# A change to a kernel

A Trainium2 kernel in raw Bass. Each change is traced through the code before it is run; then its result is given, and at the end why.

## The inputs

From the reference program:

~~~python
kernel_name = 'mk_flamingo_gated_d1_seqx_r4_3d1105'
~~~

The reference program's inputs, by name, type and shape:

~~~text
x: float32 [2, 512, 1024]
ctx_4096: float32 [2, 1024, 1024]
g_xattn: float32 [1]
g_ffn: float32 [1]
L0_xattn_x1_scale: float32 [1]
L0_xattn_x1_zp: float32 [1]
L0_xattn_x2_scale: float32 [1]
L0_xattn_x2_zp: float32 [1]
L0_ffn_W_gate: float32 [1024, 8]
L0_ffn_b_gate: float32 [8]
L0_ffn_W_e: float32 [8, 1024, 1024]
L0_ffn_b_e: float32 [8, 1024]
~~~

## The kernel

This version passes the check below. Parts that the changes do not touch are left out, as marked.

~~~python
import concourse.bass as bass
from concourse import mybir
from contextlib import ExitStack
def flamingo_gated_moe(nc, x, ctx_kv, g_xattn, g_ffn, x1_scale, x1_zp, x2_scale, x2_zp,
                       W_gate, b_gate, W_e, b_e, out):
    f32, f32r, bf16, f16 = mybir.dt.float32, mybir.dt.float32r, mybir.dt.bfloat16, mybir.dt.float16
    i32, u32, u8 = mybir.dt.int32, mybir.dt.uint32, mybir.dt.uint8
    ALU, ACT = mybir.AluOpType, mybir.ActivationFunctionType
    AX = mybir.AxisListType
    P = 128
    B, S, D = x.shape
    E = W_e.shape[0]
    KT = D // P
    NT = B * S // P
    TPB = S // P
    HB = D // 512
    TOPK = 2
    MAX_SLOTS = (TOPK * NT * P - E) // P + E
    SPE = B * S // P
    NS = MAX_SLOTS + 4
# ... lines 21 to 23 left out
    NCH = 4
    CK = KT // NCH
    CW = WSZ // NCH
    NLO = NCH - 1
# ... lines 28 to 31 left out
    w_t = W_e.rearrange("e (k p) h -> p e k h", p=P)
# ... lines 33 to 35 left out
    with ctx:
        def sb(name, shape, dt):
            return ctx.enter_context(nc.sbuf_tensor(name, shape, dt))
        def sem(name):
            return ctx.enter_context(nc.semaphore(name))
        KB = 1024
# ... lines 42 to 45 left out
        WHI, WLO, STG, YT, GB, RES, BIA = 0, 64 * KB, 128 * KB, 160 * KB, 176 * KB, 184 * KB, 192 * KB
        w_hi = at("w_hi", [P, 2 * WSZ], f32r, WHI)
        w_lo = at("w_lo", [P, 2 * WSZ], f32r, WLO)
        stage = at("stage", [P, KT, D], f32, STG)
# ... lines 50 to 53 left out
        bias = at("bias", [P, 2 * D], f32, BIA)
# ... lines 55 to 58 left out
        yT = [at(f"yT{q}", [P, KT, P], f32, YT + 4 * KB * q) for q in range(2)]
# ... lines 60 to 67 left out
        before = at("before", [P, P], bf16, YT + 8 * KB + 256)
        iota_f = at("iota_f", [P, 32], f32, YT + 8 * KB + 512)
        wg = at("wg", [P, KT, E], f32, YT + 10 * KB)
# ... lines 71 to 74 left out
        R = at("R", [P, NT * E, SPE], f16, WLO + 37 * KB)
# ... lines 76 to 81 left out
        INV1, INV2, D1, D2, C1, C1D1, C1D2, C1KDD, C2, TX, TF, TMP = range(12)
        def dv(c):
            return drv[:, c:c + 1]
# ... lines 85 to 89 left out
        rsum = sb("rsum", [P, NT], f32)
# ... lines 91 to 104 left out
        tokens = sb("tokens", [P, 2, E * SPE], f32)
        svi = sb("svi", [P, NS], u8)
        tab = sb("tab", [P, 4 * NS + E + 1], i32)
        EXPERT, WOFF, NXT, COL, BAS = 0, NS, 2 * NS, 3 * NS, 4 * NS
        idx = sb("idx", [P, (E + 1) * SPE], u32)
# ... lines 110 to 112 left out
        ps = [ctx.enter_context(nc.psum_tensor(f"ps{i}", [P, HB * 512], f32)) for i in range(2)]
        ps_q = ctx.enter_context(nc.psum_tensor("ps_q", [P, KT, P], bf16))
        ps_y = ctx.enter_context(nc.psum_tensor("ps_y", [P, KT, P], f32))
        ps_s = ctx.enter_context(nc.psum_tensor("ps_s", [P, 512], f32))
        RS_C, GT_C, CU_C = 0, NT, NT + NT * E
        s_par = sem("scales_landed")
        s_gpar = sem("gates_landed")
        s_wg = sem("gate_landed")
        s_x = [sem(f"x_landed{i}") for i in range(NT)]
        s_ctx = [sem(f"ctx_landed{i}") for i in range(CB)]
        s_w = [sem(f"w_landed{c}") for c in range(NCH)]
        s_bias = [sem(f"bias_landed{q}") for q in range(2)]
# ... lines 125 to 133 left out
        s_xq = sem("x_quantised")
        s_q1 = sem("q1_ready")
        s_qt = sem("q1T_in_psum")
        s_qe = sem("q1T_ready")
# ... lines 138 to 144 stand in the diff
        s_xn = sem("x_new_ready")
        s_y = sem("y_ready")
        s_oa = sem("x_new_with_rowsum")
        s_rs = sem("rowsums_ready")
# ... lines 149 to 151 left out
        s_ye = sem("yT_ready")
# ... lines 153 to 157 left out
        s_idx_ps = sem("indices_in_psum")
        s_idx = sem("indices_ready")
        s_col = sem("columns_ready")
        s_tab = sem("schedule_ready")
        s_hi = sem("w_hi_done")
        s_lo = sem("w_lo_done")
        s_lop = sem("w_lo_last_done")
        s_pool = sem("pool_step")
        s_g = [sem(f"gathered{q}") for q in range(2)]
# ... lines 167 to 171 left out
        s_post = sem("slot_result_ready")
# ... lines 173 to 183 left out
        def entry(eng, field, slot, hi, lo=0):
            return eng.value_load(tab[0:1, bass.ds(slot + field, 1)], min_val=lo, max_val=hi)
        def settle(eng):
            eng.sem_inc(s_settled, 1)
        @block.sync
        def _(sp):
            def load_ctx(k):
                if k >= CB:
                    sp.wait_ge(s_uc, k - CB + 1)
                sp.dma_start(stage[:, k % CB, :], ctx_t[k]).then_inc(s_ctx[k % CB], 16)
            def load_x(i):
# ... lines 195 to 209 stand in the diff
                sp.dma_start(out_t[i], xt[:, i, :]).then_inc(s_oi, 16)
            sp.wait_ge(s_uc, B * KT)
            for c in range(NLO):
                sp.dma_start(stage[:, CK * c:CK * (c + 1), :], w_t[:, 0, CK * c:CK * (c + 1), :]).then_inc(s_w[c], 16)
            for e in range(2):
                sp.dma_start(bias[:, e * D:(e + 1) * D], b_e[e].partition_broadcast(P)).then_inc(s_bias[e], 16)
            for i in range(TPB):
# ... lines 217 to 244 stand in the diff
            pool.memset(ident_b[:, :], 0.0)
            pool.memset(ident_f[:, :], 0.0)
            pool.memset(ones_b[:, :], 1.0)
            pool.memset(before[:, :], 1.0)
# ... lines 249 to 251 left out
            pool.memset(idx[:, E * SPE:], 0)
# ... lines 253 to 264 left out
                               base=0, pattern=[[1, E + 1], [-1, E]], channel_multiplier=0).then_inc(s_const, 1)
            pool.sem_inc(s_resf, 2)
            def centre_ctx(k):
                pool.wait_ge(s_uc, k + 1)
                pool.tensor_scalar(q2[:, k, :], u8c[:, k % 2, :], 1.0, -QMID, ALU.mult, ALU.add).then_inc(s_q2, 1)
            def add_corr(i):
                pool.wait_ge(s_corr, i // TPB + 1)
                if i in (0, TPB):
# ... lines 273 to 278 stand in the diff
                pool.wait_ge(s_xq, i - TPB + 1)
                pool.wait_ge(s_qt, i - 1)
                pool.tensor_scalar(q1[:, i % 2, :], u8x[:, i % 2, :], 1.0, -QMID, ALU.mult, ALU.add).then_inc(s_q1, 1)
            def split_lo0(c):
                pool.wait_ge(s_hi, c + 1)
                if c == NCH // 2:
                    pool.wait_ge(s_att, NT + B)
                pool.tensor_tensor(w_lo[:, c * CW:(c + 1) * CW], stage[:, CK * c:CK * (c + 1), :].rearrange("p k h -> p (k h)"),
                                   w_hi[:, c * CW:(c + 1) * CW].bitcast(f32), ALU.subtract
                                   ).then_inc(s_lo if c < NLO else s_lop, 1)
# ... lines 289 to 323 stand in the diff
                pool.indirect_dma_start(out=y_rows[q][:, :], out_offset=None, in_=y_dram[:, :],
# ... lines 325 to 336 stand in the diff
                                   w_hi[:, dst].bitcast(f32), ALU.subtract).then_inc(s_lop, 1)
            pool.wait_ge(s_tp, 1)
            gather(2, 0, 3)
            def step(slot, q, turn):
                pool.wait_ge(s_tp, slot + 2)
                gather(slot + 3, 1 - q, slot * 2 + 4)
                nxt = entry(pool, NXT, slot, E - 1)
                with pool.If(nxt > 0):
                    split_lo_last(nxt * NCH + NCH, bass.ds((nxt & 1) * WSZ + NLO * CW, CW))
                col = entry(pool, COL, slot, E * SPE - 1)
                pool.tensor_copy(sidx[:, q:q + 1], idx[:, bass.ds(col, 1)]).then_inc(s_pool, 1)
                pool.wait_ge(s_pool, slot * 2 + 5)
                pool.wait_ge(s_post, slot + 1)
                settle(pool)
                pool.indirect_dma_start(out=out_rows[:, :],
                                        out_offset=bass.IndirectOffsetOnAxis(ap=sidx[:, q:q + 1], axis=0),
                                        in_=res[q][:, :], in_offset=None, compute_op=ALU.add).then_inc(s_sc, 16)
                pool.wait_ge(s_sc, slot * 16 + 16)
                pool.sem_inc(s_resf, 1)
# ... lines 356 to 358 left out
            pool.wait_ge(s_g[0], ((n + 4) >> 1) * 16)
            pool.wait_ge(s_g[1], ((n + 3) >> 1) * 16)
        @block.scalar
        def _(act):
            for c, src in enumerate((x2_scale, x2_zp, g_xattn, g_ffn)):
                act.dma_start(par[:, c + 2:c + 3], src.partition_broadcast(P)).then_inc(s_par if c < 2 else s_gpar, 16)
            act.dma_start(bg[:, :], b_gate.partition_broadcast(P)).then_inc(s_gpar, 16)
            def quantise_ctx(k):
                act.wait_ge(s_ctx[k % CB], 16 * (k // CB + 1))
                if k >= 2:
                    act.wait_ge(s_q2, k - 1)
                act.activation(u8c[:, k % 2, :], stage[:, k % CB, :], ACT.Identity, scale=dv(INV2),
                               bias=par[:, 3:4]).then_inc(s_uc, 1)
            def std(which, i, n, count):
                act.wait_ge(s_var[which], count)
                act.activation(lnv[:, which, STD, i:i + n], mv[:, which, i:i + n, 1], ACT.Sqrt,
                               bias=eps[:, :]).then_inc(s_std[which], 1)
            def keep_q1T(i):
                act.wait_ge(s_qt, i + 1)
                act.activation(q1T[:, i, :, :], ps_q[:, :, :], ACT.Copy).then_inc(s_qe, 1)
            def make_corr(b):
                act.wait_ge(s_att, b * (TPB + 1) + 1)
                act.activation(corr[:, b, :], ps[(b * (TPB + 1)) % 2][:, :], ACT.Identity, scale=dv(C1D1),
                               bias=dv(C1KDD)).then_inc(s_corr, 1)
            def normalise(i):
                act.wait_ge(s_ab[1], i + 1)
                if i >= 2:
                    act.wait_ge(s_ys[i % 2], 16 * (i // 2))
                    act.wait_ge(s_yt, i - 1)
                act.activation(y[i % 2][:, :], xt[:, i, :], ACT.Identity, scale=lnv[:, 1, AA, i:i + 1],
                               bias=lnv[:, 1, BB, i:i + 1]).then_inc(s_y, 1)
                act.wait_ge(s_y, i + 1)
                act.dma_start(y_t[i], y[i % 2][:, :]).then_inc(s_ys[i % 2], 16)
# ... lines 392 to 398 stand in the diff
                act.activation(w_hi[:, c * CW:(c + 1) * CW], stage[:, CK * c:CK * (c + 1), :].rearrange("p k h -> p (k h)"),
                               ACT.Copy).then_inc(s_hi, 1)
            def quantise_x(i):
                act.wait_ge(s_ab[0], i // 2 + 1)
                if i < TPB + 2:
                    act.wait_ge(s_q1, TPB)
                else:
                    act.wait_ge(s_q1, i - 1)
                act.activation(u8x[:, i % 2, :], xt[:, i, :], ACT.Identity, scale=lnv[:, 0, AA, i:i + 1],
                               bias=lnv[:, 0, BB, i:i + 1]).then_inc(s_xq, 1)
            act.wait_ge(s_inv, 1)
            quantise_ctx(0)
            act.wait_ge(s_gpar, 16 * 3)
# ... lines 412 to 458 stand in the diff
            act.wait_ge(s_tp, 1)
            evacuate_hi(0, 0)
            act.wait_ge(s_oi, 16 * NT)
            def step(slot, q, turn):
                act.wait_ge(s_tp, slot + 2)
                act.wait_ge(s_mm, slot + 1)
                evacuate_hi(slot + 1, 1 - q)
                nxt = entry(act, NXT, slot, E - 1)
                with act.If(nxt > 0):
                    dst = act.snap((nxt & 1) * WSZ)
                    for c in range(NCH):
                        act.wait_ge(s_w[c], nxt * 16 + 16)
                        act.activation(w_hi[:, bass.ds(dst + c * CW, CW)],
                                       stage[:, CK * c:CK * (c + 1), :].rearrange("p k h -> p (k h)"),
                                       ACT.Copy).then_inc(s_hi, 1)
# ... lines 474 to 476 left out
        def _(dve):
            n_steps = [0]
            def link(ins):
                n_steps[0] += 1
                ins.then_inc(s_v, 1)
                dve.wait_ge(s_v, n_steps[0])
            dve.sem_inc(s_free, 2)
# ... lines 484 to 487 left out
            dve.tensor_scalar(dv(D2), par[:, 3:4], -1.0, QMID, ALU.mult, ALU.add).then_inc(s_inv, 1)
            dve.wait_ge(s_inv, 1)
            dve.wait_ge(s_const, 1)
            def derive():
                dve.wait_ge(s_tanh, 1)
                link(dve.tensor_scalar(dv(C1), dv(TX), par[:, 0:1], par[:, 2:3], ALU.mult, ALU.mult))
                dve.tensor_scalar(dv(C2), dv(TF), 1.0 / TOPK, None, ALU.mult)
                dve.tensor_scalar(dv(C1D1), dv(C1), dv(D1), None, ALU.mult)
                link(dve.tensor_scalar(dv(C1D2), dv(C1), dv(D2), None, ALU.mult))
                dve.tensor_scalar(dv(C1KDD), dv(C1D1), dv(D2), float(D), ALU.mult, ALU.mult).then_inc(s_drv, 1)
                dve.wait_ge(s_drv, 1)
            def stats(which, i, n_ready):
                for h in range(HB):
                    last = dve.bn_stats(st[:, which, h, :], xt[:, i, h * 512:(h + 1) * 512])
                link(last)
                last = dve.bn_aggr(mv[:, which, i, :], st[:, which, :, :].rearrange("p a b -> p (a b)"))
                if n_ready:
                    last.then_inc(s_var[which], 1)
                    dve.wait_ge(s_var[which], n_ready)
                else:
                    link(last)
            def scales(which, i, n, count):
                v = lambda c: lnv[:, which, c, i:i + n]
                mean, var = mv[:, which, i:i + n, 0], mv[:, which, i:i + n, 1]
                dve.wait_ge(s_std[which], count)
                link(dve.reciprocal(v(RST), v(STD)))
                link(dve.scalar_tensor_tensor(v(T1), var, eps[:, :], v(RST), ALU.add, ALU.mult))
                link(dve.scalar_tensor_tensor(v(T2), v(T1), -0.5, v(RST), ALU.mult, ALU.mult))
                if which == 0:
                    link(dve.scalar_tensor_tensor(v(T1), v(T2), 1.5, v(RST), ALU.add, ALU.mult))
                    link(dve.tensor_scalar(v(AA), v(T1), dv(INV1), None, ALU.mult))
                    link(dve.scalar_tensor_tensor(v(T2), mean, -1.0, v(AA), ALU.mult, ALU.mult))
                    last = dve.tensor_scalar(v(BB), v(T2), par[:, 1:2], None, ALU.add)
                else:
                    link(dve.scalar_tensor_tensor(v(AA), v(T2), 1.5, v(RST), ALU.add, ALU.mult))
                    last = dve.scalar_tensor_tensor(v(BB), mean, -1.0, v(AA), ALU.mult, ALU.mult)
                last.then_inc(s_ab[which], 1)
                dve.wait_ge(s_ab[which], count)
            def quantise_x(i):
                link(dve.tensor_scalar(u8x[:, i % 2, :], xt[:, i, :], lnv[:, 0, AA, i:i + 1], lnv[:, 0, BB, i:i + 1],
                                       ALU.mult, ALU.add))
                if i >= 2:
                    dve.wait_ge(s_qt, i - 1)
                dve.tensor_scalar(q1[:, i % 2, :], u8x[:, i % 2, :], 1.0, -QMID, ALU.mult, ALU.add).then_inc(s_q1, 1)
            def x_new(i):
                dve.wait_ge(s_att, i + 2 + i // TPB)
                dve.wait_ge(s_xc, i + 1)
# ... lines 535 to 550 stand in the diff
                link(dve.tensor_tensor(pw[:, 1], other, own, ALU.is_equal))
                dve.tensor_tensor(pw[:, 0], other, own, ALU.is_gt)
                link(dve.tensor_tensor(pw[:, 2], pw[:, 1], first, ALU.mult))
                link(dve.tensor_tensor(pw[:, 3], pw[:, 2], pw[:, 0], ALU.add))
                link(dve.tensor_reduce(rank[:, :, :], pw[:, 3], axis=AX.X, op=ALU.add))
                dve.tensor_scalar(sel[:, r, :], rank[:, :, :], float(TOPK), None, ALU.is_lt).then_inc(s_sel, 1)
                dve.wait_ge(s_sel, b + 1)
                link(dve.tensor_scalar(flip[:, :, :], sel[:, r, :], -2.0, 1.0, ALU.mult, ALU.add))
                dve.tensor_tensor(sgn[:, r, :], flip[:, :, :], tok1[:, r].unsqueeze(2).to_broadcast([P, TPB, E]), ALU.mult)
                link(dve.scalar_tensor_tensor(nback[:, :, :], rank[:, :, :], float(TOPK),
                                              back[:, r].unsqueeze(2).to_broadcast([P, TPB, E]), ALU.is_ge, ALU.mult))
            def positions(b):
# ... lines 563 to 566 left out
                if b == 0:
                    dve.sem_inc(s_sread, 1)
# ... lines 569 to 574 left out
            def slot_matrix(b):
                r = slice(b * TPB * E, (b + 1) * TPB * E)
                rows = slice(b * TPB, (b + 1) * TPB)
                per_slot = lambda a: a[:, rows, :].rearrange("p i e -> p (i e)").unsqueeze(2).to_broadcast([P, TPB * E, SPE])
                link(dve.tensor_tensor(cmp[:, r, :], per_slot(pH),
                                       iota_f[:, 0:SPE].unsqueeze(1).to_broadcast([P, TPB * E, SPE]), ALU.is_equal))
                dve.tensor_tensor(R[:, r, :], cmp[:, r, :], per_slot(sgn), ALU.mult).then_inc(s_R, 1)
# ... lines 582 to 621 stand in the diff
            count, base_, rest = cnt[:, 0, :], cnt[:, 1, :], cnt[:, 2, :]
# ... lines 623 to 628 stand in the diff
            link(dve.tensor_reduce(base_[:, 0:E + 1], tri9[:, :, :], axis=AX.X, op=ALU.add))
            slot_no = iota_f[:, 0:NS].unsqueeze(2).to_broadcast([P, NS, E - 1])
            ends = base_[:, 1:E].unsqueeze(1).to_broadcast([P, NS, E - 1])
            starts = base_[:, 0:E - 1].unsqueeze(1).to_broadcast([P, NS, E - 1])
            per_expert = lambda a: a.unsqueeze(1).to_broadcast([P, NS, E - 1])
            link(dve.tensor_tensor(sc[:, 0], slot_no, ends, ALU.is_ge))
            dve.tensor_reduce(sv[:, 0, :], sc[:, 0], axis=AX.X, op=ALU.add)
# ... lines 636 to 646 stand in the diff
            dve.tensor_copy(tab[:, NXT:NXT + NS], sv[:, 4, :])
            dve.tensor_scalar(weight[:, :], tokens[:, 0, :], 0.0, dv(C2), ALU.is_lt, ALU.mult)
            link(dve.tensor_scalar(svi[:, :], sv[:, 0, :], 0.5, -0.25, ALU.mult, ALU.add))
            link(dve.tensor_copy(sv[:, 2, :], svi[:, :]))
            link(dve.scalar_tensor_tensor(sv[:, 3, :], sv[:, 2, :], -2.0, sv[:, 0, :], ALU.mult, ALU.add))
            dve.tensor_copy(tab[:, EXPERT:EXPERT + NS], sv[:, 0, :])
            dve.tensor_scalar(tab[:, WOFF:WOFF + NS], sv[:, 3, :], float(WSZ), None, ALU.mult)
            dve.tensor_copy(tab[:, BAS:BAS + E + 1], base_[:, 0:E + 1]).then_inc(s_tab, 1)
            dve.wait_ge(s_idx, 1)
# ... lines 656 to 659 left out
            def split_lo(c, chunk_no, dst):
                dve.wait_ge(s_hi, chunk_no)
                dve.tensor_tensor(w_lo[:, dst], stage[:, CK * c:CK * (c + 1), :].rearrange("p k h -> p (k h)"),
                                  w_hi[:, dst].bitcast(f32), ALU.subtract).then_inc(s_lo, 1)
            dve.wait_ge(s_eh, 1)
            evacuate_lo(0)
            dve.wait_ge(s_lo, NLO)
            dve.wait_ge(s_oi, 16 * NT)
            def step(slot, q, turn):
                dve.wait_ge(s_eh, slot + 2)
# ... lines 670 to 677 left out
                for b in range(2):
                    with dve.If(woff == b * WSZ):
                        dve.wait_ge(s_bias[b], ((expert + 2) >> 1) * 16)
                        settle(dve)
                col = entry(dve, COL, slot, E * SPE - 1)
                dve.wait_ge(s_mm, slot + 2)
                dve.wait_ge(s_resf, slot + 1)
                dve.tensor_tensor(res[q][:, :], ps[q][:, :], bias[:, bass.ds(woff >> 3, D)], ALU.add).then_inc(s_free, 1)
                dve.wait_ge(s_free, slot + 3)
                dve.tensor_scalar(res[q][:, :], res[q][:, :], 0.0, weight[:, bass.ds(col, 1)],
                                  ALU.max, ALU.mult).then_inc(s_post, 1)
            slots(dve, step)
        @block.tensor
        def _(pe):
            pe.wait_ge(s_const, 1)
            def transpose_q1(i):
                pe.wait_ge(s_q1, i + 1)
                if i >= 1:
                    pe.wait_ge(s_qe, i)
# ... lines 697 to 712 stand in the diff
                if u == 2 or u == TPB + 3:
                    pe.wait_ge(s_corr, b + 1)
                if i >= 2 and u != TPB + 3:
                    pe.wait_ge(s_xn, i - 1 if i != TPB else TPB)
                pe.wait_ge(s_qe, i + 1)
                for k in range(KT):
                    for h in range(HB):
                        last = pe.matmul(ps[u % 2][:, h * 512:(h + 1) * 512], q1T[:, i, k, :],
                                         q2[:, b * KT + k, h * 512:(h + 1) * 512], start=(k == 0), stop=(k == KT - 1))
                last.then_inc(s_att, 1)
            def transpose_y(i):
                pe.wait_ge(s_y, i + 1)
                if i >= 1:
                    pe.wait_ge(s_ye, i)
                for k in range(KT):
                    last = pe.transpose(ps_y[:, k, :], y[i % 2][:, k * P:(k + 1) * P], ident_f[:, :])
                last.then_inc(s_yt, 1)
            def rowsum(i):
                pe.wait_ge(s_qe, i + 1)
# ... lines 732 to 754 stand in the diff
                cols = lambda a: ps_s[:, CU_C + a * E:CU_C + end * E].rearrange("p (i e) -> p i e", e=E)
                pe.matmul(cols(first), before[:, :], sel[:, first:end, :], start=True, stop=False)
                for j in range(min(end - 1, NT)):
                    a = max(first, j + 1)
# ... lines 759 to 782 stand in the diff
                      sel[:, NT:NT + 1, :].to_broadcast([P, SPE, E]), start=True, stop=False)
            for i in range(NT):
                pe.wait_ge(s_oh, i + 1)
                for e in range(E):
                    last = pe.matmul(ps_s[:, e * SPE:(e + 1) * SPE], onehot[i][:, :, e], R[:, i * E + e, :],
                                     start=False, stop=(i == NT - 1 and e == E - 1))
            last.then_inc(s_idx_ps, 1)
            def transpose_slot(q):
                for k in range(KT):
                    last = pe.transpose(ps_y[:, k, :], y_rows[q][:, k * P:(k + 1) * P], ident_f[:, :])
                last.then_inc(s_tp, 1)
            pe.wait_ge(s_tab, 1)
            pe.wait_ge(s_idx_ps, 1)
            pe.sem_inc(s_mm, 1)
            pe.wait_ge(s_g[0], 16)
            transpose_slot(0)
            def step(slot, q, turn):
                pe.wait_ge(s_g[1 - q], turn * 16 + (16 if q == 0 else 32))
                pe.wait_ge(s_el, slot + 1)
# ... lines 802 to 804 left out
                pe.wait_ge(s_free, slot + 1)
                for k in range(KT):
                    if k % CK == 0 and k < NLO * CK:
                        pe.wait_ge(s_lo, expert * NLO + (k // CK + 1))
                    elif k % CK == 0:
                        pe.wait_ge(s_lop, expert + 1)
                    for lhs, w in ((yT_hi, w_hi), (yT_hi, w_lo), (yT_lo, w_hi)):
                        for h in range(HB):
                            last = pe.matmul(ps[q][:, h * 512:(h + 1) * 512], lhs[q][:, k, :],
# ... lines 814 to 816 left out
                last.then_inc(s_mm, 1)
# ... lines 818 to 839 left out
~~~

## The check

Each version is built for the chip and then run in the instruction-level simulator with its race detector on. The run must end, and the outputs must be finite and agree with the reference within bounds. A version can fail by a data race, a semaphore race, a deadlock, NaN or inf, wrong values, a read of memory that it has not written, or a refusal by the build. The simulator fills memory that was never written with NaN and refuses most reads of bytes that still belong to an earlier tile.

## Change 1, to the kernel above

~~~diff
--- before.py
+++ after.py
@@ -138,7 +138,8 @@
         s_uc = sem("ctx_quantised")
         s_q2 = sem("q2_ready")
         s_att = sem("attn_in_psum")
-        s_small = sem("small_in_psum")
+        s_rsum = sem("rowsums_in_psum")
+        s_gate = sem("logits_in_psum")
         s_sread = sem("small_read")
         s_corr = sem("corr_ready")
         s_xc = sem("x_plus_corr")
@@ -195,15 +196,24 @@
                 sp.dma_start(xt[:, i, :], x_t[i]).then_inc(s_x[i], 16)
             for c, src in enumerate((x1_scale, x1_zp)):
                 sp.dma_start(par[:, c:c + 1], src.partition_broadcast(P)).then_inc(s_par, 16)
-            for i in range(TPB):
+            for i in range(2):
                 load_x(i)
                 load_ctx(i)
-            for k in range(TPB, KT):
+            for k in (2, 3):
                 load_ctx(k)
-            for i in range(TPB, NT):
-                load_x(i)
+            load_x(2)
+            for k in range(4, KT):
+                load_ctx(k)
+            load_x(3)
+            load_x(4)
+            load_ctx(KT)
+            load_x(5)
+            load_ctx(KT + 1)
+            load_x(6)
             sp.dma_start(wg[:, :, :], W_gate.rearrange("(k p) e -> p k e", p=P)).then_inc(s_wg, 16)
-            for k in range(KT, 2 * KT):
+            load_ctx(KT + 2)
+            load_x(7)
+            for k in range(KT + 3, 2 * KT):
                 load_ctx(k)
             def store_x_new(i):
                 sp.wait_ge(s_oa, i + 1)
@@ -217,28 +227,36 @@
                 store_x_new(i)
             sp.wait_ge(s_xc, NT)
             sp.dma_start(stage[:, CK * NLO:, :], w_t[:, 0, CK * NLO:, :]).then_inc(s_w[NLO], 16)
-            for i in range(TPB, NT):
-                store_x_new(i)
-            with sp.Fori(1, E) as n:
+            def load_chunk(c, n):
+                sp.wait_ge(s_hi, (n - 1) * NCH + c + 1)
+                settle(sp)
+                if c < NLO:
+                    sp.wait_ge(s_lo, (n - 1) * NLO + c + 1)
+                else:
+                    sp.wait_ge(s_lop, n)
+                settle(sp)
+                w = w_t[:, 1, CK * c:CK * (c + 1), :] if isinstance(n, int) else \
+                    w_t[:, bass.ds(n, 1), CK * c:CK * (c + 1), :].rearrange("p e k h -> p (e k) h")
+                sp.dma_start(stage[:, CK * c:CK * (c + 1), :], w).then_inc(s_w[c], 16)
+            store_x_new(TPB)
+            store_x_new(TPB + 1)
+            load_chunk(0, 1)
+            store_x_new(TPB + 2)
+            load_chunk(1, 1)
+            store_x_new(TPB + 3)
+            sp.wait_ge(s_g[1], 16)
+            load_chunk(2, 1)
+            load_chunk(3, 1)
+            with sp.Fori(2, E) as n:
                 for c in range(NCH):
-                    sp.wait_ge(s_hi, n * NCH - NCH + c + 1)
-                    settle(sp)
-                    if c < NLO:
-                        sp.wait_ge(s_lo, n * NLO - NLO + c + 1)
-                    else:
-                        sp.wait_ge(s_lop, n)
-                    sp.dma_start(stage[:, CK * c:CK * (c + 1), :],
-                                 w_t[:, bass.ds(n, 1), CK * c:CK * (c + 1), :].rearrange("p e k h -> p (e k) h")
-                                 ).then_inc(s_w[c], 16)
-                with sp.If(n > 1):
-                    sp.wait_ge(s_post, entry(sp, BAS - 1, n, MAX_SLOTS, lo=1))
-                    settle(sp)
-                    for q in range(2):
-                        with sp.If((n & 1) == q):
-                            sp.dma_start(bias[:, q * D:(q + 1) * D],
-                                         b_e[bass.ds(n, 1), :].rearrange("a d -> (a d)").partition_broadcast(P)
-                                         ).then_inc(s_bias[q], 16)
-                    sp.nop()
+                    load_chunk(c, n)
+                sp.wait_ge(s_post, entry(sp, BAS - 1, n, MAX_SLOTS, lo=1))
+                settle(sp)
+                for q in range(2):
+                    with sp.If((n & 1) == q):
+                        sp.dma_start(bias[:, q * D:(q + 1) * D],
+                                     b_e[bass.ds(n, 1), :].rearrange("a d -> (a d)").partition_broadcast(P)
+                                     ).then_inc(s_bias[q], 16)
                 sp.nop()
         @block.gpsimd
         def _(pool):
@@ -273,6 +291,7 @@
                     pool.wait_ge(s_q1, i + TPB)
                 pool.tensor_tensor(xt[:, i, :], xt[:, i, :], corr[:, i // TPB, :], ALU.add).then_inc(s_xc, 1)
             def add_rowsum(i):
+                pool.wait_ge(s_rs, i // TPB + 1)
                 pool.wait_ge(s_y, i + 1)
                 pool.tensor_scalar(xt[:, i, :], xt[:, i, :], 1.0, rsum[:, i:i + 1], ALU.mult, ALU.add).then_inc(s_oa, 1)
             def centre_q1(i):
@@ -289,35 +308,41 @@
             for k in range(KT):
                 centre_ctx(k)
             add_corr(0)
-            centre_q1(TPB)
-            centre_q1(TPB + 1)
             add_corr(1)
             centre_ctx(KT)
-            centre_q1(TPB + 2)
-            centre_q1(TPB + 3)
+            centre_ctx(KT + 1)
             add_corr(2)
-            for k in range(KT + 1, KT + 4):
+            centre_ctx(KT + 2)
+            add_corr(3)
+            for k in range(KT + 3, KT + 7):
                 centre_ctx(k)
-            add_corr(3)
-            for k in range(KT + 4, 2 * KT):
-                centre_ctx(k)
+            centre_q1(TPB)
+            centre_ctx(KT + 7)
+            centre_q1(TPB + 1)
             pool.wait_ge(s_att, TPB + 1)
             pool.iota(iota_pe[:, :, :], [[1, P], [0, E]], base=0, channel_multiplier=0,
                       allow_small_or_imprecise_dtypes=True).then_inc(s_iota, 1)
             add_corr(TPB)
-            pool.wait_ge(s_rs, 1)
-            for i in range(TPB):
+            add_corr(TPB + 1)
+            centre_q1(TPB + 2)
+            centre_q1(TPB + 3)
+            add_corr(TPB + 2)
+            add_corr(TPB + 3)
+            for i in range(TPB + 1):
                 add_rowsum(i)
-                if i < TPB - 1:
-                    add_corr(TPB + 1 + i)
-            for c in range(NCH // 2):
-                split_lo0(c)
-            for i in range(TPB, NT):
-                add_rowsum(i)
-            for c in range(NCH // 2, NCH):
-                split_lo0(c)
+            split_lo0(0)
+            add_rowsum(TPB + 1)
+            split_lo0(1)
+            add_rowsum(TPB + 2)
+            add_rowsum(TPB + 3)
+            split_lo0(2)
+            split_lo0(3)
+            FIRST = "first slot"
             def gather(slot, q, step):
-                col = entry(pool, COL, slot, (E + 1) * SPE - 1)
+                if slot is FIRST:
+                    col = 0
+                else:
+                    col = entry(pool, COL, slot, (E + 1) * SPE - 1)
                 pool.tensor_copy(gidx[:, q:q + 1], idx[:, bass.ds(col, 1)]).then_inc(s_pool, 1)
                 pool.wait_ge(s_pool, step)
                 settle(pool)
@@ -325,12 +350,12 @@
                                         in_offset=bass.IndirectOffsetOnAxis(ap=gidx[:, q:q + 1], axis=0)
                                         ).then_inc(s_g[q], 16)
             pool.wait_ge(s_idx, 1)
-            pool.wait_ge(s_col, 1)
             for q in range(2):
                 pool.wait_ge(s_ys[q], 16 * NT // 2)
             pool.wait_ge(s_oi, 16 * NT)
-            for q in range(2):
-                gather(q, q, q + 1)
+            gather(FIRST, 0, 1)
+            pool.wait_ge(s_col, 1)
+            gather(1, 1, 2)
             def split_lo_last(chunk_no, dst):
                 pool.wait_ge(s_hi, chunk_no)
                 pool.tensor_tensor(w_lo[:, dst], stage[:, CK * NLO:, :].rearrange("p k h -> p (k h)"),
@@ -392,7 +417,7 @@
             def keep_yT(i):
                 act.wait_ge(s_yt, i + 1)
                 if i >= 2:
-                    act.wait_ge(s_small, i + 1)
+                    act.wait_ge(s_gate, i - 1)
                 act.activation(yT[i % 2][:, :, :], ps_y[:, :, :], ACT.Copy).then_inc(s_ye, 1)
             def split_hi0(c):
                 act.wait_ge(s_w[c], 16)
@@ -412,47 +437,64 @@
             act.activation(drv[:, TX:TF + 1], par[:, 4:6], ACT.Tanh).then_inc(s_tanh, 1)
             quantise_ctx(1)
             std(0, 0, 2, 1)
-            quantise_ctx(2)
-            quantise_ctx(3)
+            for k in (2, 3, 4):
+                quantise_ctx(k)
             keep_q1T(0)
-            quantise_ctx(4)
+            quantise_ctx(5)
             keep_q1T(1)
-            std(0, 2, 2, 2)
-            quantise_ctx(5)
             quantise_ctx(6)
-            keep_q1T(2)
             quantise_ctx(7)
-            keep_q1T(3)
-            std(0, 4, 2, 3)
             act.wait_ge(s_drv, 1)
             make_corr(0)
+            std(0, 2, 2, 2)
+            quantise_ctx(KT)
+            keep_q1T(2)
+            keep_q1T(3)
+            quantise_ctx(KT + 1)
+            std(1, 0, 1, 1)
+            quantise_ctx(KT + 2)
+            normalise(0)
+            std(1, 1, 1, 2)
+            quantise_ctx(KT + 3)
+            keep_yT(0)
+            normalise(1)
+            quantise_ctx(KT + 4)
+            std(1, 2, 1, 3)
+            std(0, 4, 2, 3)
+            quantise_ctx(KT + 5)
+            keep_yT(1)
+            normalise(2)
+            quantise_ctx(KT + 6)
             quantise_x(TPB)
+            std(1, 3, 1, 4)
+            quantise_ctx(KT + 7)
             quantise_x(TPB + 1)
+            keep_yT(2)
             std(0, 6, 2, 4)
-            quantise_ctx(KT)
             keep_q1T(TPB)
+            normalise(3)
+            keep_q1T(TPB + 1)
             quantise_x(TPB + 2)
-            more_ctx = {0: (KT + 1, KT + 2), 1: (KT + 3, KT + 4), 2: (KT + 5, KT + 6), 3: (KT + 7,)}
-            for i in range(NT + 1):
-                if i == TPB:
-                    make_corr(1)
-                if i < NT:
-                    std(1, i, 1, i + 1)
-                if i == 0:
-                    keep_q1T(TPB + 1)
-                if 1 <= i:
+            make_corr(1)
+            keep_yT(3)
+            quantise_x(TPB + 3)
+            keep_q1T(TPB + 2)
+            std(1, 4, 1, 5)
+            normalise(4)
+            keep_yT(4)
+            keep_q1T(TPB + 3)
+            split_hi0(0)
+            for i in range(TPB + 1, NT):
+                std(1, i, 1, i + 1)
+                normalise(i)
+                if i < NT - 1:
+                    split_hi0(i - TPB)
+                if i == NT - 2:
                     keep_yT(i - 1)
-                if i < NT:
-                    normalise(i)
-                if i == 0:
-                    quantise_x(TPB + 3)
-                if i == 1:
-                    keep_q1T(TPB + 2)
-                    keep_q1T(TPB + 3)
-                for k in more_ctx.get(i, ()):
-                    quantise_ctx(k)
-                if TPB < i <= TPB + NCH:
-                    split_hi0(i - TPB - 1)
+                if i == NT - 1:
+                    keep_yT(i - 1)
+                    keep_yT(i)
+            split_hi0(NCH - 1)
             def evacuate_hi(slot, q):
                 act.activation(yT_hi[q][:, :, :], ps_y[:, :, :], ACT.Copy).then_inc(s_eh, 1)
             act.wait_ge(s_tab, 1)
@@ -535,16 +577,18 @@
                 dve.scalar_tensor_tensor(xt[:, i, :], ps[(i + 1 + i // TPB) % 2][:, :], dv(C1), xt[:, i, :],
                                          ALU.mult, ALU.add).then_inc(s_xn, 1)
                 dve.wait_ge(s_xn, i + 1)
-            def read_rowsums():
-                dve.tensor_scalar(rsum[:, :], ps_s[:, RS_C:RS_C + NT], dv(C1D2), None, ALU.mult).then_inc(s_rs, 1)
-                dve.wait_ge(s_rs, 1)
-                dve.sem_inc(s_sread, 1)
+            def read_rowsums(b):
+                r = slice(b * TPB, (b + 1) * TPB)
+                dve.wait_ge(s_rsum, (b + 1) * TPB)
+                dve.tensor_scalar(rsum[:, r], ps_s[:, RS_C + b * TPB:RS_C + (b + 1) * TPB], dv(C1D2), None,
+                                  ALU.mult).then_inc(s_rs, 1)
+                dve.wait_ge(s_rs, b + 1)
             def select(b):
                 r = slice(b * TPB, (b + 1) * TPB)
                 g0 = GT_C + b * TPB * E
                 dve.tensor_tensor(lg[:, :, :], ps_s[:, g0:g0 + TPB * E].rearrange("p (i e) -> p i e", e=E),
                                   bg[:, :].unsqueeze(1).to_broadcast([P, TPB, E]), ALU.add).then_inc(s_sread, 1)
-                dve.wait_ge(s_sread, 2 * b + 2)
+                dve.wait_ge(s_sread, 2 * b + 1)
                 other = lg[:, :, :].unsqueeze(2).to_broadcast([P, TPB, E, E])
                 own = lg[:, :, :].unsqueeze(3).to_broadcast([P, TPB, E, E])
                 first = tri[:, 0:E, :].unsqueeze(1).to_broadcast([P, TPB, E, E])
@@ -582,40 +626,50 @@
             def x_stats(i):
                 dve.wait_ge(s_x[i], 16)
                 stats(0, i, i // 2 + 1 if i % 2 else 0)
+            def new_stats(i):
+                x_new(i)
+                stats(1, i, i + 1)
             x_stats(0)
             x_stats(1)
-            x_stats(2)
             scales(0, 0, 2, 1)
             quantise_x(0)
             quantise_x(1)
+            derive()
+            x_stats(2)
             x_stats(3)
-            derive()
             scales(0, 2, 2, 2)
             quantise_x(2)
             quantise_x(3)
+            new_stats(0)
+            x_new(1)
+            scales(1, 0, 1, 1)
+            stats(1, 1, 2)
             x_stats(4)
+            scales(1, 1, 1, 2)
+            new_stats(2)
             x_stats(5)
+            scales(1, 2, 1, 3)
             scales(0, 4, 2, 3)
+            new_stats(3)
             x_stats(6)
+            scales(1, 3, 1, 4)
             x_stats(7)
             scales(0, 6, 2, 4)
-            for i in range(NT):
-                x_new(i)
-                stats(1, i, i + 1)
-                if i == TPB - 1:
-                    dve.wait_ge(s_small, TPB)
-                    read_rowsums()
-                scales(1, i, 1, i + 1)
-                if i == TPB + 1:
-                    dve.wait_ge(s_small, TPB + 2)
-                    select(0)
+            for i in range(TPB, NT):
                 if i == TPB + 2:
                     dve.wait_ge(s_cnt, 1)
+                    read_rowsums(1)
                     positions(0)
+                new_stats(i)
+                scales(1, i, 1, i + 1)
+                if i == TPB:
+                    dve.wait_ge(s_gate, TPB)
+                    read_rowsums(0)
+                    select(0)
             slot_matrix(0)
             dve.wait_ge(s_iota, 1)
             make_onehots(0)
-            dve.wait_ge(s_small, NT + 2)
+            dve.wait_ge(s_gate, NT)
             select(1)
             dve.wait_ge(s_cnt, 2)
             positions(1)
@@ -623,6 +677,11 @@
             link(dve.tensor_scalar(cnt8[:, :], ps_s[:, CU_C + NT * E:CU_C + (NT + 1) * E], 1.0 / P, 0.494, ALU.mult, ALU.add))
             slot_matrix(1)
             make_onehots(1)
+            dve.wait_ge(s_idx_ps, 1)
+            tok = tokens[:, 0, :]
+            link(dve.tensor_copy(tok, ps_s[:, 0:E * SPE]))
+            link(dve.scalar_tensor_tensor(tokens[:, 1, :], tok, -1.0, tok, ALU.mult, ALU.max))
+            dve.tensor_scalar(idx[:, 0:E * SPE], tokens[:, 1, :], 1.0, -1.0, ALU.max, ALU.add).then_inc(s_idx, 1)
             link(dve.tensor_scalar(count[:, 0:E], cnt8[:, :], 1.0, None, ALU.max))
             dve.tensor_scalar(rest[:, 0:E], count[:, 0:E], -1.0, float(SPE), ALU.mult, ALU.add)
             link(dve.tensor_tensor(tri9[:, :, :], tri[:, :, :], count[:, 0:E].unsqueeze(1).to_broadcast([P, E + 1, E]), ALU.mult))
@@ -636,11 +695,6 @@
             link(dve.tensor_tensor(sc[:, 1], sc[:, 0], per_expert(rest[:, 0:E - 1]), ALU.mult))
             link(dve.tensor_reduce(sv[:, 1, :], sc[:, 1], axis=AX.X, op=ALU.add))
             dve.tensor_tensor(tab[:, COL:COL + NS], sv[:, 1, :], iota_f[:, 0:NS], ALU.add).then_inc(s_col, 1)
-            dve.wait_ge(s_idx_ps, 1)
-            tok = tokens[:, 0, :]
-            link(dve.tensor_copy(tok, ps_s[:, 0:E * SPE]))
-            link(dve.scalar_tensor_tensor(tokens[:, 1, :], tok, -1.0, tok, ALU.mult, ALU.max))
-            dve.tensor_scalar(idx[:, 0:E * SPE], tokens[:, 1, :], 1.0, -1.0, ALU.max, ALU.add).then_inc(s_idx, 1)
             link(dve.tensor_tensor(sc[:, 0], slot_no, starts, ALU.is_equal))
             link(dve.tensor_tensor(sc[:, 1], sc[:, 0], per_expert(iota_f[:, 1:E]), ALU.mult))
             link(dve.tensor_reduce(sv[:, 4, :], sc[:, 1], axis=AX.X, op=ALU.add))
@@ -697,16 +751,17 @@
                 for k in range(KT):
                     last = pe.transpose(ps_q[:, k, :], q1[:, i % 2, k * P:(k + 1) * P], ident_b[:, :])
                 last.then_inc(s_qt, 1)
-            def column_sums(b):
+            def column_sums(b, blocks):
                 u = b * (TPB + 1)
                 if u >= 2:
                     pe.wait_ge(s_xn, u - 2)
-                for k in range(KT):
+                for k in blocks:
                     pe.wait_ge(s_q2, b * KT + k + 1)
                     for h in range(HB):
                         last = pe.matmul(ps[u % 2][:, h * 512:(h + 1) * 512], ones_b[:, :],
                                          q2[:, b * KT + k, h * 512:(h + 1) * 512], start=(k == 0), stop=(k == KT - 1))
-                last.then_inc(s_att, 1)
+                if k == KT - 1:
+                    last.then_inc(s_att, 1)
             def attention(i):
                 b = i // TPB
                 u = i + 1 + b
@@ -732,23 +787,18 @@
                 for k in range(KT):
                     last = pe.matmul(ps_s[:, RS_C + i:RS_C + i + 1], q1T[:, i, k, :], ones_b[:, 0:1],
                                      start=(k == 0), stop=(k == KT - 1))
-                return last
-            def small(i):
-                for group, reads in ((TPB, 1), (TPB + 2, 2), (TPB + 3, 3)):
-                    if i == group:
-                        pe.wait_ge(s_sread, reads)
-                if i < TPB:
-                    last = rowsum(i)
-                if i == TPB - 1:
-                    for j in range(TPB, NT):
-                        last = rowsum(j)
-                if 2 <= i:
-                    pe.wait_ge(s_ye, i - 1)
-                    g = GT_C + (i - 2) * E
-                    for k in range(KT):
-                        last = pe.matmul(ps_s[:, g:g + E], yT[i % 2][:, k, :], wg[:, k, :],
-                                         start=(k == 0), stop=(k == KT - 1))
-                last.then_inc(s_small, 1)
+                last.then_inc(s_rsum, 1)
+            def gate(i):
+                if i == 0:
+                    pe.wait_ge(s_wg, 16)
+                if i == TPB:
+                    pe.wait_ge(s_sread, 2)
+                pe.wait_ge(s_ye, i + 1)
+                g = GT_C + i * E
+                for k in range(KT):
+                    last = pe.matmul(ps_s[:, g:g + E], yT[i % 2][:, k, :], wg[:, k, :],
+                                     start=(k == 0), stop=(k == KT - 1))
+                last.then_inc(s_gate, 1)
             def counts(b):
                 first, end = b * TPB, TPB if b == 0 else NT + 1
                 pe.wait_ge(s_sel, b + 1)
@@ -759,24 +809,43 @@
                     last = pe.matmul(cols(a), ones_b[:, :], sel[:, j:j + 1, :].to_broadcast([P, end - a, E]),
                                      start=False, stop=(j == min(end - 1, NT) - 1))
                 last.then_inc(s_cnt, 1)
-            for i in range(TPB):
-                transpose_q1(i)
-            column_sums(0)
-            for i in range(NT + 2):
-                if i == TPB:
-                    column_sums(1)
-                if i < NT:
-                    attention(i)
-                if i == 2:
-                    pe.wait_ge(s_wg, 16)
-                small(i)
-                if i in (1, 2):
-                    transpose_q1(TPB + 2 * i - 2)
-                    transpose_q1(TPB + 2 * i - 1)
-                if 1 <= i <= NT:
-                    transpose_y(i - 1)
-                if i == TPB + 2:
-                    counts(0)
+            def attend(i):
+                attention(i)
+                rowsum(i)
+            transpose_q1(0)
+            transpose_q1(1)
+            column_sums(0, range(KT))
+            attend(0)
+            attend(1)
+            transpose_q1(2)
+            transpose_q1(3)
+            attend(2)
+            transpose_y(0)
+            attend(3)
+            gate(0)
+            for i in (1, 2):
+                transpose_y(i)
+                gate(i)
+            column_sums(1, range(KT))
+            transpose_q1(TPB)
+            transpose_q1(TPB + 1)
+            transpose_y(3)
+            attend(TPB)
+            gate(3)
+            transpose_q1(TPB + 2)
+            attention(TPB + 1)
+            transpose_y(4)
+            transpose_q1(TPB + 3)
+            pe.wait_ge(s_sread, 1)
+            rowsum(TPB + 1)
+            attend(TPB + 2)
+            rowsum(TPB + 3)
+            counts(0)
+            attention(TPB + 3)
+            for i in range(TPB + 1, NT):
+                transpose_y(i)
+                gate(i - 1)
+            gate(NT - 1)
             counts(1)
             pe.wait_ge(s_R, 2)
             pe.matmul(ps_s[:, 0:E * SPE].rearrange("p (a b) -> p a b", b=E), ones_b[:, :],
~~~

### Trace

1. Hunks in order.
 - Semaphores: `s_small` becomes `s_rsum` and `s_gate`.
 - SP loads: `load_x` and `load_ctx` are interleaved differently; `wg` moves earlier.
 - SP stores: `load_chunk` is new, with expert 1's chunks unrolled and `Fori(2, E)`; it touches `stage`, `s_hi`, `s_lo`, `s_lop`, `s_w`.
 - Pool: `add_rowsum` gains `s_rs`; the order of `add_corr`, `centre_q1`, `centre_ctx`, `add_rowsum`, `split_lo0` changes; the first gather uses column 0.
 - ACT: `keep_yT` waits on `s_gate`; the schedule is rewritten.
 - DVE: `read_rowsums(b)` is split, the `s_sread` counts change, the order of statistics changes, and the index read from `ps_s` moves ahead of the slot table.
 - PE: `column_sums` takes blocks, `small` splits into `rowsum` and `gate`, and the main order is rewritten.

2. Constants. `x_stats(0)` to `x_stats(7)` and the `TPB`, `TPB + 3`, `NT - 1` uses give TPB = 4, NT = 8, KT = 8 (centre_ctx reaches `KT + 7` as the last of 2·KT), B = 2.

3. Does `ps_s` (one bank) see PE writes during DVE reads? PE order on it: rowsum 0 to 3, gate 0 to 2, rowsum 4, gate 3, then `pe.wait_ge(s_sread, 1)`, rowsum 5 to 7, `counts(0)`, then gate 4 behind `pe.wait_ge(s_sread, 2)`. DVE waits `s_gate` 4, reads the row sums, waits `s_rs`, then the `select(0)` read raises `s_sread` to 1. The next write is rowsum 5, behind that wait. The second read comes after `s_cnt` 1, when rowsums 5 to 7 are already issued before `counts(0)`; matmuls complete in program order. `positions(0)` then gives `s_sread` 2. `select(1)` waits for 2·1+1 = 3. The counts agree, so this bank is ordered in the lines printed.

4. Does a `start` matmul spoil another open group in that bank? The Trainium skill states under PSUM that `first_mm` clears the bits of the whole bank over the written quadrants, leaving data. Each rowsum and gate group finishes before the next begins, so cleared bits cost nothing.

5. `ps[u % 2]`: column_sums(1) is u = 5 and waits `s_xn` 3, which covers u = 3 (x_new(2)). attention(4), u = 6, waits `s_xn` 4, covering u = 4. attention(5), u = 7 = TPB + 3, waits `s_corr` 2, covering make_corr(1). attention(6), u = 8, waits `s_xn` 5. All are reuse-safe.

6. `yT[i % 2]`: `keep_yT(2)` waits `s_gate` 1, which is gate(0), the reader of yT[0]. For i = 7 it waits 6, gate(5). That matches.

7. Start-up progress. PE transposes 0 and 1, then needs `s_q2` 8 for column_sums(0). ACT reaches quantise_ctx(7) after keep_q1T(0) and keep_q1T(1), whose q1 blocks come from DVE's quantise_x(0) and (1). make_corr(0) needs `s_drv`, and DVE runs `derive()` right after quantise_x(1). Then std(0, 2, 2, 2) serves scales(0, 2), and quantise_x(2) and (3) bring `s_q1` to 4. Nothing is circular here.

8. Pool. `add_corr(i)` is:
 `pool.wait_ge(s_corr, i // TPB + 1)`
 `if i in (0, TPB):`
 `pool.wait_ge(s_q1, i + TPB)`
 For i = 0 it waits `s_q1` 4; DVE's four quantise_x calls supply it. For i = 4 it waits `s_q1` 8. Line numbers confirm the body: line 272 is the `if`, and the hunk at 273 opens with the wait at deeper indentation, as unchanged context.

9. Who supplies 8? DVE runs `quantise_x` only for blocks 0, 1, 2, 3, so 4 increments. The rest come from `centre_q1(4)` to `centre_q1(7)`, on Pool: `pool.tensor_scalar(q1[:, i % 2, :], ...).then_inc(s_q1, 1)`. ACT's `quantise_x` increments `s_xq`, not `s_q1`.

10. Pool's order before: centre_q1 4, 5, add_corr(1), centre_ctx, centre_q1 6, 7, and later add_corr(TPB). `s_q1` is 8 by then.
 Order after: `centre_q1(TPB)`, `centre_ctx(KT + 7)`, `centre_q1(TPB + 1)`, wait `s_att` 5, iota, `add_corr(TPB)`, `add_corr(TPB + 1)`, `centre_q1(TPB + 2)`, `centre_q1(TPB + 3)`.
 At add_corr(4), `s_q1` is 4 + 2 = 6. The two missing increments stand behind the blocked wait on the same queue.

11. Could Pool pass that wait? The Trainium skill describes each engine as having its own instruction stream and program counter, with the GpSimd queue strict FIFO; a wait ahead of later instructions blocks them. No branch surrounds the call and no other printed increment of `s_q1` exists. The value 8 is unreachable.

12. Is that point reached? `centre_ctx` 8 to 15 need ACT's quantise_ctx, which interleaves with std(1, 0..3) and normalise 0 to 3. Those need x_new(0..3), hence `s_xc` 1 to 4, from add_corr(0..3), which Pool issues before centre_ctx(11). centre_q1(4) waits `s_xq` 1 from ACT quantise_x(4) and `s_qt` 3. `s_att` 5 comes from attention(3). PE then does column_sums(1) with `s_q2` 16, and ACT's make_corr(1) gives `s_corr` 2. Only `s_q1` remains unmet.

13. Consequence: `transpose_q1(TPB + 2)` waits `s_q1` 7 on PE, ACT waits in keep_q1T(6) for `s_qt` 7, and DVE waits `s_xc` 5 in x_new(4). Every engine stalls behind Pool.

14. Remaining places. Gather column 0 for slot 0: `idx` is covered by `s_idx` before it, and slot 0's COL reasonably starts at 0. `load_chunk(c, 1)` waits `s_hi` c + 1 and `s_lo` c + 1, or `s_lop` 1, before overwriting `stage`. The added `s_rs` wait in add_rowsum is met by the two read_rowsums calls. The `ps_s` index read now precedes the table but still follows `s_idx_ps` 1. None fails earlier.

15. Weighing: no race shows in the portion that executes, while the circular wait in step 10 is independent of timing. The forecast is a hang, with Pool in `add_corr(TPB)` waiting for `s_q1` to reach 8 while it stands at 6.

Verdict before the run: it deadlocks (chance of passing: 3 in 100).

### Result

The version deadlocked.

~~~text
DeadlockException: Deadlock detected!
simulate(): machine quiescent with 13 timeline(s) still parked — deadlock:
  Core 0: PL waits for an instruction of its own.
  The program has branches, so an instruction said to be still to come may never run.
  Core 0: PL is stuck at I-349 (TensorTensor, kernel.py:292): q1_ready (Sem136) is 6 and must be >= 8. PL I-354 (TensorScalarPtr, kernel.py:300) would add 1, but comes 3 instructions after this wait, on the same engine; 1 more instruction would add to it.
  Core 0: PE is stuck at I-2119 (EventSemaphore, just before kernel.py:752): q1_ready (Sem136) is 6 and must be >= 7. PL I-354 (TensorScalarPtr, kernel.py:300) would add 1, but comes 3 instructions after I-349, wh
~~~

## Trying a fix

Step 10 found it: PL at I-349 is `add_corr(TPB)`, with `q1_ready` 6 against 8, while I-354 is a `centre_q1` behind it. PE's 7 is `transpose_q1(TPB + 2)`; the message is cut there. Both remaining `centre_q1` calls must precede this wait, which guards `xt`.

~~~diff
--- before.py
+++ after.py
@@ -323,8 +323,8 @@
             pool.iota(iota_pe[:, :, :], [[1, P], [0, E]], base=0, channel_multiplier=0,
                       allow_small_or_imprecise_dtypes=True).then_inc(s_iota, 1)
+            centre_q1(TPB + 2)
+            centre_q1(TPB + 3)
             add_corr(TPB)
             add_corr(TPB + 1)
-            centre_q1(TPB + 2)
-            centre_q1(TPB + 3)
             add_corr(TPB + 2)
             add_corr(TPB + 3)
~~~

Pool now raises `s_q1` to 8 before it waits for 8. The moved calls need `s_xq` 4 and `s_qt` 6. ACT reaches `quantise_x(TPB + 3)` after `make_corr(1)` and `keep_yT(3)`, and PE feeds both before `attend(TPB)`, so neither needs `add_corr(TPB)`. The later `s_sread`, `s_gate` and `s_rs` counts close on recount. The remaining risk is a hidden fault in the second half, such as memory overlap set by left-out lines. Chance of passing: 77 in 100.

The patched version passed the check.

The run confirms that the cycle is gone and that nothing after it fails the check; the patched version was not run on a chip. The patch cures the fault and adds no wait: the wait of `add_corr(TPB)` for `s_q1` 8 stood before the change too, and covers all four blocks where block 4 alone needs 5. Keeping that wait puts `add_corr(TPB)` and `add_corr(TPB + 1)` behind `centre_q1(TPB + 2)` and `centre_q1(TPB + 3)` again, so the change's place for them ahead of those calls is given up. The forecast's `s_sread` recount rests partly on left-out lines of `positions`.

## Why change 1 failed

The deciding rule comes from the code: a wait cannot be met by an increment queued behind it on its own engine. The Trainium skill's page on the chip's architecture gives each engine one instruction stream, and its page on debugging hangs lists unsatisfiable semaphore waits as a cause. Before the change the same wait stood, but all four `centre_q1` calls preceded it. A chip would hang too; not run.

The trace in hindsight. The forecast was right. Step 10 decided it, and step 11 closed the way out. Two side remarks are false and decide nothing. Step 1 has `wg` moving earlier, but its load moves later: 16 `load_x` and `load_ctx` calls preceded it and now 17 do. Step 12 has `quantise_ctx` interleaved with `normalise` 0 to 3, but `normalise(3)` comes after the last of them, `quantise_ctx(KT + 7)`. The first run settles that Pool reaches `add_corr(TPB)`. Step 3 rests partly on left-out lines of `positions`, where the `ps_s` reads before `dve.sem_inc(s_sread, 1)` are not printed. Step 14's "reasonably starts at 0" was a guess, but the patched version keeps that column and passed: `count` is at least 1, so slot 0 is below every entry of `ends`, and its `COL` is 0, if the left-out fills of `tri` and `iota_f` are a strict triangle and a count from 0. The trace named no second fault, and the run of the patched version showed none.

To carry over. When calls on one in-order engine are reordered, recount each semaphore wait there against the increments issued before it, above all where one wait at the first block covers a whole batch that the new order splits.
